# A change to a kernel

A Trainium2 kernel in Tile. Each change is traced through the code before it is run; then its result is given, and at the end why.

## The reference

~~~python
import numpy as np
import jax
import jax.numpy as jnp
def _softmax(x, axis=-1):
    return jax.nn.softmax(x, axis=axis)
def _gelu(x):
    return jax.nn.gelu(x, approximate=True)
def _silu(x):
    return jax.nn.silu(x)
def _sigmoid(x):
    return jax.nn.sigmoid(x)
def _layernorm(x, axis=-1, eps=1e-05):
    m = jnp.mean(x, axis=axis, keepdims=True)
    v = jnp.var(x, axis=axis, keepdims=True)
    return (x - m) / jnp.sqrt(v + eps)
def _scatter_add(tgt, idx, src, axis=0):
    return tgt.at[idx].add(src)
def _segment_sum(src, seg, n):
    return jax.ops.segment_sum(src, seg, n)
kernel_name = 'mk_cond_resid_d2_seqx_r2_fb6e60'
def setup_inputs(seed: int=0):
    np.random.seed(seed)
    _w = jnp.asarray
    def _rec_inputs():
        import jax
        import jax.numpy as jnp
        _rk = jax.random.key(seed)
        x = -0.000125 + 0.9999 * jax.random.normal(jax.random.fold_in(_rk, 1), (8, 512, 512), jnp.float32)
        _lenS = 512 - jax.random.randint(jax.random.fold_in(_rk, 7), (8,), 0, max(1, 512 // 4) + 1, jnp.int32)
        _lenS2 = 512 - jax.random.randint(jax.random.fold_in(_rk, 8), (8,), 0, max(1, 512 // 4) + 1, jnp.int32)
        cond_1024 = -0.00493535 + 1.00056 * jax.random.normal(jax.random.fold_in(_rk, 11), (8, 512), jnp.float32)
        return (x, cond_1024)
    x, cond_1024 = _rec_inputs()
    def _L0_cond_setup():
        import jax, jax.numpy as jnp
        import numpy as np
        N, T, D, H = (64, 256, 512, 512)
        def lstm_scan(x, h0, Wx, Wh, b):
            xW = jnp.einsum('ntd,dg->ntg', x, Wx) + b
            Hdim = h0.shape[1]
            c0 = jnp.zeros_like(h0)
            def step(carry, xw_t):
                prev_h, prev_c = carry
                a = xw_t + prev_h @ Wh
                i = jax.nn.sigmoid(a[:, :Hdim])
                f = jax.nn.sigmoid(a[:, Hdim:2 * Hdim])
                o = jax.nn.sigmoid(a[:, 2 * Hdim:3 * Hdim])
                g = jnp.tanh(a[:, 3 * Hdim:])
                next_c = f * prev_c + i * g
                next_h = o * jnp.tanh(next_c)
                return ((next_h, next_c), next_h)
            _, hs = jax.lax.scan(step, (h0, c0), jnp.swapaxes(xW, 0, 1))
            return jnp.swapaxes(hs, 0, 1)
        key = jax.random.key(seed)
        k1, k2, k3, k4 = jax.random.split(key, 4)
        x = jax.random.normal(k1, (N, T, D), dtype=jnp.float32)
        h0 = jax.random.normal(k2, (N, H), dtype=jnp.float32)
        Wx = jax.random.normal(k3, (D, 4 * H), dtype=jnp.float32) / np.sqrt(D)
        Wh = jax.random.normal(k4, (H, 4 * H), dtype=jnp.float32) / np.sqrt(H)
        b = jnp.zeros((4 * H,), dtype=jnp.float32)
        return {'x': x, 'h0': h0, 'Wx': Wx, 'Wh': Wh, 'b': b}
    _L0_cond_all = _L0_cond_setup()
    _L0_cond_in = {k: v for k, v in _L0_cond_all.items() if k in ('Wx', 'Wh', 'b')}
    del _L0_cond_all
    def _L1_cond_setup():
        import jax, jax.numpy as jnp
        import numpy as np
        key = jax.random.key(seed)
        ks = jax.random.split(key, 8)
        B, L, D, N, K = (4, 2048, 512, 64, 4)
        return {'x': jax.random.normal(ks[0], (B, L, D), dtype=jnp.float32), 'conv_w': jax.random.normal(ks[1], (K, 1, D), dtype=jnp.float32) * 0.1, 'conv_b': jnp.zeros((D,), dtype=jnp.float32), 'Wp': jax.random.normal(ks[2], (D, 2 * N), dtype=jnp.float32) * (1.0 / np.sqrt(D)), 'bp': jnp.zeros((2 * N,), dtype=jnp.float32), 'Ws': jax.random.normal(ks[3], (D, N), dtype=jnp.float32) * (1.0 / np.sqrt(D)), 'bs': jnp.zeros((N,), dtype=jnp.float32), 'A_log': jax.random.normal(ks[4], (N,), dtype=jnp.float32) * 0.02, 'dt_log': jax.random.normal(ks[5], (N,), dtype=jnp.float32) * 0.02, 'Wo': jax.random.normal(ks[6], (N, D), dtype=jnp.float32) * (1.0 / np.sqrt(N)), 'bo': jnp.zeros((D,), dtype=jnp.float32)}
    _L1_cond_all = _L1_cond_setup()
    _L1_cond_in = {k: v for k, v in _L1_cond_all.items() if k in ('conv_b', 'Wp', 'bp', 'Ws', 'bs', 'A_log', 'dt_log', 'Wo', 'bo')}
    del _L1_cond_all
    return {'x': x, 'cond_1024': cond_1024, 'L0_cond_Wx': _L0_cond_in['Wx'], 'L0_cond_Wh': _L0_cond_in['Wh'], 'L0_cond_b': _L0_cond_in['b'], 'L1_cond_conv_b': _L1_cond_in['conv_b'], 'L1_cond_Wp': _L1_cond_in['Wp'], 'L1_cond_bp': _L1_cond_in['bp'], 'L1_cond_Ws': _L1_cond_in['Ws'], 'L1_cond_bs': _L1_cond_in['bs'], 'L1_cond_A_log': _L1_cond_in['A_log'], 'L1_cond_dt_log': _L1_cond_in['dt_log'], 'L1_cond_Wo': _L1_cond_in['Wo'], 'L1_cond_bo': _L1_cond_in['bo']}
def reference(x, cond_1024, L0_cond_Wx, L0_cond_Wh, L0_cond_b, L1_cond_conv_b, L1_cond_Wp, L1_cond_bp, L1_cond_Ws, L1_cond_bs, L1_cond_A_log, L1_cond_dt_log, L1_cond_Wo, L1_cond_bo):
    import jax
    import jax.numpy as jnp
    def _L0_cond_ref(x, h0, Wx, Wh, b):
        import jax, jax.numpy as jnp
        import numpy as np
        N, T, D, H = (64, 256, 512, 512)
        def lstm_scan(x, h0, Wx, Wh, b):
            xW = jnp.einsum('ntd,dg->ntg', x, Wx) + b
            Hdim = h0.shape[1]
            c0 = jnp.zeros_like(h0)
            def step(carry, xw_t):
                prev_h, prev_c = carry
                a = xw_t + prev_h @ Wh
                i = jax.nn.sigmoid(a[:, :Hdim])
                f = jax.nn.sigmoid(a[:, Hdim:2 * Hdim])
                o = jax.nn.sigmoid(a[:, 2 * Hdim:3 * Hdim])
                g = jnp.tanh(a[:, 3 * Hdim:])
                next_c = f * prev_c + i * g
                next_h = o * jnp.tanh(next_c)
                return ((next_h, next_c), next_h)
            _, hs = jax.lax.scan(step, (h0, c0), jnp.swapaxes(xW, 0, 1))
            return jnp.swapaxes(hs, 0, 1)
        return lstm_scan(x, h0, Wx, Wh, b)
    def _L1_cond_ref(x, conv_w, conv_b, Wp, bp, Ws, bs, A_log, dt_log, Wo, bo):
        import jax, jax.numpy as jnp
        import numpy as np
        B, L, D = x.shape
        K = conv_w.shape[0]
        N = Ws.shape[1]
        x_pad = jnp.pad(x, ((0, 0), (K - 1, 0), (0, 0)))
        conv = conv_b + sum((x_pad[:, k:k + L, :] * conv_w[k, 0] for k in range(K)))
        proj = conv @ Wp + bp
        B_t = jax.nn.softplus(proj[..., :N])
        C_t = jnp.tanh(proj[..., N:])
        u = x @ Ws + bs
        A = -jax.nn.softplus(A_log)
        dt = jax.nn.softplus(dt_log)
        decay = 1.0 + dt * A
        def step(state, inputs):
            u_t, b_t, c_t = inputs
            state = decay * state + dt * b_t * u_t
            return (state, c_t * state)
        init = jnp.zeros((B, N), dtype=x.dtype)
        xs = tuple((jnp.swapaxes(a, 0, 1) for a in (u, B_t, C_t)))
        _, ys = jax.lax.scan(step, init, xs, unroll=4)
        y = jnp.swapaxes(ys, 0, 1)
        return y @ Wo + bo
    x = x + _L0_cond_ref(x, cond_1024, L0_cond_Wx, L0_cond_Wh, L0_cond_b)
    x = x + _L1_cond_ref(x, cond_1024[:, None, :], L1_cond_conv_b, L1_cond_Wp, L1_cond_bp, L1_cond_Ws, L1_cond_bs, L1_cond_A_log, L1_cond_dt_log, L1_cond_Wo, L1_cond_bo)
    return x
_drawn_inputs = setup_inputs
def setup_inputs(seed=0):
    import zlib
    import numpy as np
    out = dict(_drawn_inputs(seed))
    spreads = {'L0_cond_b': (0.0, 0.1),
     'L1_cond_conv_b': (0.0, 0.1),
     'L1_cond_bp': (0.0, 0.1),
     'L1_cond_bs': (0.0, 0.1),
     'L1_cond_bo': (0.0, 0.1)}
    factors = {'L1_cond_A_log': 6.591, 'L1_cond_dt_log': 4.592}
    for name, (base, spread) in spreads.items():
        noise = np.random.default_rng([zlib.crc32(name.encode()), seed]).standard_normal(out[name].shape)
        drawn = base * np.exp(spread * noise) if base else spread * noise
        out[name] = jnp.asarray(drawn.astype(out[name].dtype))
    for name, factor in factors.items():
        out[name] = (out[name] * factor).astype(out[name].dtype)
    return out
~~~

## The kernel

This version passes the check below. Lines that stand in the diff are not repeated here, as marked.

~~~python
from contextlib import ExitStack
import concourse.bass as bass
import concourse.tile as tile
from concourse import mybir
from concourse.masks import make_identity
from concourse._compat import with_exitstack
F16 = mybir.dt.float16
F32 = mybir.dt.float32
I32 = mybir.dt.int32
AF = mybir.ActivationFunctionType
ALU = mybir.AluOpType
AX = mybir.AxisListType
PSUM = bass.MemoryType.PSUM
# ... lines 14 to 37 stand in the diff
        self.free = {i: -10 for i in range(len(banks))}
    def add(self, eng, fn, deps=(), after=-1, gap=1, take=None, give=None, cost=1):
        k = self.n
        self.n += 1
        self.q[eng].append((k, fn, tuple(d for d in deps if d is not None), after, gap, take, give, cost))
        return k
    def _try(self, eng, step):
        q = self.q[eng]
        if not q:
            return 0
        k, fn, deps, after, gap, take, give, cost = q[0]
        if step is not None and step <= after:
            return 0
        for d in deps:
            if d not in self.done or (step is not None and self.done[d] + gap > step):
                return 0
        if take is not None:
            ok = [i for i, f in self.free.items() if step is None or f < step]
            if not ok:
                return 0
            i = min(ok, key=lambda i: self.free[i])
            take["i"], take["b"] = i, self.banks[i]
            del self.free[i]
        q.pop(0)
        fn()
        self.done[k] = -10 if step is None else step
        if give is not None:
            self.free[give["i"]] = self.done[k]
# ... lines 66 to 79 stand in the diff
    NBLK = T // BLK
    l1blocks = [(i * BLK, BLK, 0) for i in range(NBLK - 1)] + [(T - 32, 16, 4), (T - 16, 8, 4), (T - 8, 8, 2)]
    v, s, pe, sp = nc.vector, nc.scalar, nc.tensor, nc.sync
    cp = ctx.enter_context(tc.tile_pool(name="cp", bufs=1))
# ... lines 84 to 95 stand in the diff
        t = cp.tile(list(src.shape), F32, name=name)
        q.dma_start(t, src)
        return t
    def load_x(n, t0=0, t1=BLK):
# ... lines 100 to 141 stand in the diff
            v.memset(gate[h][i], 0.0)
    hln2 = cp.tile([128, 1], F32, name="hln2")
    v.memset(hln2, LN2 / 2)
    half = cp.tile([128, 1], F32, name="half")
    v.memset(half, 0.5)
    def softplus_act(a, e, x):
        s.activation(e, a, AF.Exp, scale=-1.0)
        s.activation(a, a, AF.Tanh, scale=0.5, bias=hln2[0:64])
        s.activation(x, a, AF.Square, scale=-0.5, bias=half[0:64])
    def softplus_dve(a, e, x, r, p):
        return [lambda: v.tensor_scalar(p, x, SC4[4], SC4[3], op0=ALU.mult, op1=ALU.add),
                lambda: v.scalar_tensor_tensor(e, a, 1.0, e, op0=ALU.add, op1=ALU.mult),
                lambda: v.tensor_tensor(p, p, x, op=ALU.mult),
                lambda: v.scalar_tensor_tensor(p, p, SC4[2], x, op0=ALU.add, op1=ALU.mult),
                lambda: v.scalar_tensor_tensor(p, p, SC4[1], x, op0=ALU.add, op1=ALU.mult),
                lambda: v.scalar_tensor_tensor(p, p, SC4[0], e, op0=ALU.add, op1=ALU.mult),
                lambda: v.tensor_tensor(r, r, p, op=ALU.add)]
    dect = {}
    for L in sorted(set(L for _, L, _ in l1blocks)):
        dect[L] = cp.tile([64, NB, L], F32, name=f"dect{L}")
# ... lines 162 to 169 stand in the diff
    dt = sp2[3][:, 1:2]
    dec = cp.tile([64, 1], F32, name="dec")
    decay = [lambda: v.tensor_scalar(sp2[3], al2, 0.0, None, op0=ALU.max), *softplus_dve(*sp2),
             lambda: v.tensor_tensor(dec, sp2[3][:, 0:1], dt, op=ALU.mult),
# ... lines 174 to 284 stand in the diff
        last = fl.add("pl", lambda k=k: pe.matmul(bk0["b"][:, 0:1], wp[:, k], cb[:, k:k + 1], start=k == 0, stop=k == 3),
                      take=bk0 if k == 0 else None)
    fl.add("al", lambda: s.activation(bpc, bk0["b"][:, 0:1], AF.Identity, bias=bp), deps=(last,), gap=0, give=bk0)
# ... lines 288 to 306 stand in the diff
        N = L * NB
        A = t0 + L - 1
        X, Xp = x2b[i % 3], x2b[(i + 2) % 3]
        H0 = 7 * NB
        Lp = l1blocks[i - 1][1] if i else 0
        p1 = hist[-1] if i else {}
        p2 = hist[-2] if i > 1 else {}
        me = {}
# ... lines 315 to 321 stand in the diff
            halo = fl.add("al", lambda: s.activation(X[:, :, 0:H0], Xp[:, :, Lp * NB:Lp * NB + H0], AF.Copy),
                          deps=(p1["x2"], free), after=A)
        x2 = []
# ... lines 325 to 331 stand in the diff
        cvd = {}
        for j in range(8):
            for k in range(pk, 4):
                def f(k=k, j=j):
                    src = X[:, k, j * NB:j * NB + N]
                    if j:
                        v.scalar_tensor_tensor(cv[:, k, 0:N], src, cond[:, k, j:j + 1], cv[:, k, 0:N],
                                               op0=ALU.mult, op1=ALU.add)
                    elif pk:
                        s.activation(cv[:, k, 0:N], src, AF.Copy, scale=cond[:, k, 0:1])
                    else:
                        s.activation(cv[:, k, 0:N], src, AF.Identity, bias=cb[:, k:k + 1], scale=cond[:, k, 0:1])
                deps = (halo, x2[k], p1.get("proj")) if j == 0 else (cvd[k],) if j == 1 else ()
                cvd[k] = fl.add("dve" if j else "al", f, after=A, deps=deps, cost=cost)
        bk = {}
        for k in range(4):
            def f(k=k, bk=bk):
                pe.matmul(bk["b"][0:64, 0:N], ws[:, k], X[:, k, H0:H0 + N], start=k == 0, stop=k == 3)
            last = fl.add("pl", f, deps=(x2[k], p2.get("u")), after=A, take=bk if k == 0 else None, cost=unit)
        fl.add("al", lambda bk=bk: s.activation(u[:, 0:N], bk["b"][0:64, 0:N], AF.Identity, bias=bs),
               deps=(last,), gap=0, give=bk)
        bk = {}
        mms = [(wpj[:, j, k], X[:, k, j * NB:j * NB + N], (halo, x2[k])) for k in range(pk) for j in range(8)]
        mms += [(wp[:, k], cv[:, k, 0:N], (cvd[k],)) for k in range(pk, 4)]
        for m, (w_, r_, deps) in enumerate(mms):
            def f(m=m, w_=w_, r_=r_, bk=bk):
                pe.matmul(bk["b"][:, 0:N], w_, r_, start=m == 0, stop=m == len(mms) - 1)
            last = fl.add("pl", f, deps=deps, after=A, take=None if m else bk, cost=unit)
        me["proj"] = last
        b = bpc if pk else bp
        def act1(bk=bk):
            s.activation(ab[:, 0:N], bk["b"][0:64, 0:N], AF.Abs, bias=b[0:64])
            s.activation(rl[:, 0:N], bk["b"][0:64, 0:N], AF.Relu, bias=b[0:64])
        def act2(bk=bk):
            softplus_act(ab[:, 0:N], e[:, 0:N], x[:, 0:N])
            s.activation(C[:, 0:N], bk["b"][64:128, 0:N], AF.Tanh, bias=b[64:128])
        last = fl.add("al2", act1, deps=(last, p2.get("wo")), gap=0)
        last = fl.add("al2", act2, deps=(last, p1.get("y")), give=bk)
        for f in softplus_dve(ab[:, 0:N], e[:, 0:N], x[:, 0:N], rl[:, 0:N], w[:, 0:N]):
            fl.add("d2", f, deps=(last,), cost=cost)
        def tb(a):
            return a[:, 0:N].rearrange("p (t b) -> p t b", b=NB)
        def bt(a):
            return a[:, 0:N].rearrange("p (b t) -> p t b", b=NB)
        me["u"] = fl.add("d2", lambda: v.scalar_tensor_tensor(bt(e), tb(rl), dt, tb(u), op0=ALU.mult, op1=ALU.mult),
                         cost=cost)
        fl.add("d2", lambda: v.scalar_tensor_tensor(bt(e)[:, 0], carry, dec, bt(e)[:, 0],
                                                    op0=ALU.mult, op1=ALU.add), cost=0.3)
        fl.add("d2", lambda: v.tensor_tensor_scan(w[:, 0:N], dect[L].rearrange("p b t -> p (b t)"), e[:, 0:N], 0.0,
                                                  op0=ALU.mult, op1=ALU.add), cost=cost)
        fl.add("d2", lambda: v.tensor_copy(carry, bt(w)[:, L - 1]), cost=0.2)
        me["y"] = y = fl.add("d2", lambda: v.tensor_tensor(tb(C), tb(C), bt(w), op=ALU.mult), cost=cost)
        kb = min(2 * NT // N, 4)
        for k0 in range(0, 4, kb):
            bk = {}
            for k in range(k0, k0 + kb):
                def f(k=k, bk=bk):
                    pe.matmul(bk["b"][:, k % kb * N:k % kb * N + N], wo[:, k], C[:, 0:N], start=True, stop=True)
                me["wo"] = last = fl.add("pl2", f, deps=(y,), take=None if k % kb else bk, cost=unit)
            for k in range(k0, k0 + kb):
                def g(k=k, bk=bk):
                    v.scalar_tensor_tensor(o[:, k, 0:N], bk["b"][:, k % kb * N:k % kb * N + N], bo[:, k:k + 1],
                                           X[:, k, H0:H0 + N], op0=ALU.add, op1=ALU.add)
# ... lines 395 to 425 stand in the diff
            v.transpose(self.Z[:, 6:8].rearrange("p g r -> p (g r)"), self.P[:, 192:256])
        def a(self):
            o = self.o
            v.tensor_tensor(self.zp[:, 0:48].rearrange("p (g b) -> p g b", b=8),
                            self.Z[:, 0:6, o:o + 8], self.Z[:, 0:6, o + 8:o + 16], op=ALU.add)
        def b(self):
            o = self.o
# ... lines 433 to 453 stand in the diff
            v.tensor_tensor(self.hf, r8(self.G1), r8(self.tc), op=ALU.mult)
        def l(self):
# ... lines 456 to 509 stand in the diff
    dummy(TAILD)
    while nl1 < len(l1blocks):
        add_l1(nl1, *l1blocks[nl1])
        nl1 += 1
    fl.drain(("al2", "d2", "d2", "d2", "pl", "pl", "dve", "al"))
    fl.drain()
    assert not any(fl.q.values())
    ms.__exit__(None, None, None)
def layout(x, cond, Wx, Wh, b, cb, Wp, bp, Ws, bs, Al, dl, Wo, bo):
    import numpy as np
# ... lines 520 to 539 stand in the diff
    import numpy as np
    return np.ascontiguousarray(o.reshape(4, 32, 4, T, 8).transpose(4, 3, 0, 2, 1).reshape(8, T, 512))
def kernel(x, cond_1024, L0_cond_Wx, L0_cond_Wh, L0_cond_b, L1_cond_conv_b, L1_cond_Wp, L1_cond_bp,
           L1_cond_Ws, L1_cond_bs, L1_cond_A_log, L1_cond_dt_log, L1_cond_Wo, L1_cond_bo):
    import numpy as _np
    import concourse.bacc as _bacc
    import concourse.tile as _tile
    from concourse import mybir as _mybir
    from concourse.bass_utils import run_bass_kernel_spmd as _run
    ins = layout(*(_np.asarray(a) for a in (
        x, cond_1024, L0_cond_Wx, L0_cond_Wh, L0_cond_b, L1_cond_conv_b, L1_cond_Wp, L1_cond_bp,
        L1_cond_Ws, L1_cond_bs, L1_cond_A_log, L1_cond_dt_log, L1_cond_Wo, L1_cond_bo)))
    T = x.shape[1]
    nc = _bacc.Bacc("TRN2", target_bir_lowering=False, num_devices=1)
    arrays, args = {}, []
    for name, a in ins.items():
        arrays[f"in_{name}_dram"] = a
        args.append(nc.dram_tensor(f"in_{name}_dram", a.shape, _mybir.dt.from_np(a.dtype), kind="ExternalInput").ap())
    args.append(nc.dram_tensor("out_0_dram", (128, 4, T, 8), F32, kind="ExternalOutput").ap())
    with _tile.TileContext(nc) as tc:
        lstm_conv_ssm_kernel(tc, *args)
    r = _run(nc, [arrays], core_ids=[0])
    return unlayout(r.results[0]["out_0_dram"], T)
~~~

## The check

Each version is built for the chip and then run in the instruction-level simulator with its race detector on. The run must end, and the outputs must be finite and agree with the reference within bounds. A version can fail by a data race, a semaphore race, a deadlock, NaN or inf, wrong values, a read of memory that it has not written, or a refusal by the build. The simulator fills memory that was never written with NaN and refuses most reads of bytes that still belong to an earlier tile. Tile gives a tile its slot at its first write; tiles of one tag take their slots in the order in which the code first writes them, while other ready work may be reordered; a deadlock over slots is found when the kernel is built.

## Change 1, to the kernel above

~~~diff
--- before.py
+++ after.py
@@ -14,24 +14,17 @@
 NB = 8
 BLK = 32
 NT = BLK * NB
-XB = 16
-NX = XB * NB
-ZS = 128.0
 EXP1 = float(1 << 23)
-ORDER = (
-    "f TA tA aA P bA gA oA vA cA jA kA TB iA mA aB tB gB pA lA bB vB cB oB kB E jB mB iB lB pB f P f",
-    "TA tA aA gA bA TB vA aB cA oA gB tB jA kA bB vB iA oB mA pA cB lA jB kB E mB iB pB lB f")
-PE_ORDER = (((0, 0), (0, 1), (0, 2), (0, 3), (1, 0), (1, 1), (1, 2), (1, 3)),
-            ((1, 0), (1, 1), (0, 0), (0, 1), (0, 2), (0, 3), (1, 2), (1, 3)))
-PE_ROOM = (4, 8)
-LAST = 3
-DUMMY = (6, 12)
+FMAX = 65504.0
+ORDER = "TA tA aA gA bA TB vA oA aB gB cA jA tB kA bB oB vB pA mA iA jB cB lA kB pB iB mB lB f f E"
+PE_ORDER = ((0, 0), (0, 1), (1, 0), (0, 2), (0, 3), (1, 1), (1, 2), (1, 3))
+DUMMY = 4
 TAILD = 14
 LN2 = 0.6931471805599453
 SC4 = (0.50000000196943715, 0.16666578983769903, 0.10006213430882915, 0.06990354708447671, 0.07043664317052891)
 class Filler:
     def __init__(self, banks):
-        self.q = {q: [] for q in ("pe", "act", "pl2", "d2", "al2", "pl", "dve", "al", "sp")}
+        self.q = {q: [] for q in ("po", "xa", "xd", "pl2", "d2", "al2", "pl", "dve", "al", "sp")}
         self.done = {}
         self.n = 0
         self.banks = banks
@@ -66,14 +59,14 @@
         return cost
     def pop(self, eng, step):
         return self._try(eng, step)
-    def drain(self, engs=("pe", "act", "al2", "d2", "d2", "d2", "pl2", "pl2", "pl", "pl", "dve", "al", "sp"),
+    def drain(self, engs=("po", "xa", "xd", "al2", "d2", "d2", "d2", "pl2", "pl2", "pl", "pl", "dve", "al", "sp"),
               upto=None):
         def more(e):
             return self.q[e] and (upto is None or self.q[e][0][0] <= upto)
         while any([more(e) and self._try(e, None) for e in engs]):
             pass
 @with_exitstack
-def lstm_conv_ssm_kernel(ctx: ExitStack, tc: tile.TileContext, xT, condT, wx, wh, bgp, cbp, wpp, bpp,
+def lstm_conv_ssm_kernel(ctx: ExitStack, tc: tile.TileContext, xT, condT, wx, wh, brow, cbp, wpp, bpp,
                          wsp, bsp, alogp, dtlogp, wop, bop, outT):
     nc = tc.nc
     T = xT.shape[2]
@@ -84,12 +77,18 @@
     st = ctx.enter_context(tc.tile_pool(name="st", bufs=2))
     pp = ctx.enter_context(tc.tile_pool(name="pp", bufs=1, space=PSUM))
     xbuf = [cp.tile([128, 4, NT], F32, name=f"x{i}") for i in range(4)]
-    wx_sb = cp.tile([128, 4, 16, 128], F32, name="wx_sb")
-    whh = cp.tile([128, 4, 4, 512], F16, name="whh")
-    whl = cp.tile([128, 4, 4, 512], F16, name="whl")
-    xw2 = cp.tile([128, 2, XB // 2, 16, 32], F32, name="xw2")
-    xw = [cp.tile([128, XB // 2, 16, 32], F32, name="xw0"), xw2[:, 0], xw2[:, 1]]
-    wraw = xw2.rearrange("p a m g r -> p (a m g r)").rearrange("p (k q c) -> p k q c", k=4, q=4)
+    wb = [[cp.tile([128, 4, 4, 512], F16, name=f"w{m}{p}") for p in "hl"] for m in "hx"]
+    wraw = cp.tile([128, 8, 2048], F32, name="wraw")
+    def carve(slot, off, shape, parts=128):
+        n = 1
+        for d in shape:
+            n *= d
+        a = wraw[0:parts, slot, off:off + n]
+        if len(shape) == 2:
+            a = a.rearrange("p (a b) -> p a b", a=shape[0])
+        elif len(shape) == 3:
+            a = a.rearrange("p (a b c) -> p a b c", a=shape[0], b=shape[1])
+        return a
     ms = tc.manual_schedule()
     ms.__enter__()
     def const(src, name, q=sp):
@@ -100,42 +99,47 @@
         if n < NBLK:
             sp.dma_start(xbuf[n % 4][:, :, t0 * NB:t1 * NB],
                          xT[:, :, n * BLK + t0:n * BLK + t1, :].rearrange("p k t b -> p k (t b)"))
-    cond, bg = const(condT, "cond", s), const(bgp, "bg", s)
-    al2 = cp.tile([64, 2], F32, name="al2")
-    s.dma_start(al2[:, 0:1], alogp)
-    s.dma_start(al2[:, 1:2], dtlogp)
-    whc = [(k, 0, 4) for k in range(3)] + [(3, 0, 2), (3, 2, 4)]
-    for k, q0, q1 in whc:
-        sp.dma_start(wraw[:, k, q0:q1], wh[:, k, q0:q1])
-    load_x(0, 0, XB)
-    for g in range(0, 16, 4):
-        sp.dma_start(wx_sb[:, :, g:g + 4], wx[:, :, g:g + 4])
-    load_x(0, XB, BLK)
+    seq = [(m, k) for k in range(4) for m in range(2)]
+    for c, (m, k) in enumerate(seq):
+        for q in range(2):
+            sp.dma_start(wraw[:, c, 1024 * q:1024 * q + 1024],
+                         (wh, wx)[m][:, k, 2 * q:2 * q + 2].rearrange("p q c -> p (q c)"))
+        if c == 0:
+            cond = const(condT, "cond", s)
+            braw = cp.tile([64, 512], F32, name="braw")
+            nc.gpsimd.memset(braw, 0.0)
+            s.dma_start(braw[0:4], brow)
+            s.dma_start(braw[32:36], brow)
+            al2 = cp.tile([64, 2], F32, name="al2")
+            s.dma_start(al2[:, 0:1], alogp)
+            s.dma_start(al2[:, 1:2], dtlogp)
+        if c == 1:
+            load_x(0, 0, 16)
+    load_x(0, 16, BLK)
     load_x(1)
     cb, wp, bp = const(cbp, "cb"), const(wpp, "wp"), const(bpp, "bp")
     ws, bs, wo, bo = const(wsp, "ws"), const(bsp, "bs"), const(wop, "wo"), const(bop, "bo")
     hb = [cp.tile([128, 4, BLK, NB], F32, name=f"hb{i}") for i in range(2)]
     stat = [cp.tile([128, 4, 32], F16, name=f"stat{i}") for i in range(2)]
-    gate = [[cp.tile([128, 96], F32, name=f"gate{h}{i}") for i in range(2)] for h in range(2)]
+    xs = [cp.tile([128, 4, BLK // 2, 32], F16, name=f"xs{i}") for i in range(2)]
+    xc = cp.tile([128, 4, NT], F32, name="xc")
+    gate = [[cp.tile([128, 128], F32, name=f"gate{h}{i}") for i in range(2)] for h in range(2)]
     x2b = [cp.tile([128, 4, 7 * NB + NT], F32, name=f"x2b{i}") for i in range(3)]
     hpb = [[pp.tile([128, 512], F32, name=f"hp{h}{i}") for i in range(2)] for h in range(2)]
     hp = [[t[:, 0:256] for t in r] for r in hpb]
-    zp = [pp.tile([128, 96], F32, name=f"zp{i}") for i in range(2)]
+    zp = [pp.tile([128, 64], F32, name=f"zp{i}") for i in range(2)]
     fps = [pp.tile([128, 2 * NT], F32, name=f"fps{i}") for i in range(2)]
-    lps = fps[0]
     ident = cp.tile([128, 128], F32, name="ident")
     make_identity(nc, ident)
-    for t in (xw[0], *x2b):
+    bmov = cp.tile([128, 512], F16, name="bmov")
+    nc.gpsimd.memset(bmov, 0.0)
+    bst = cp.tile([128, 4, 32], F16, name="bst")
+    v.memset(bst, 0.0)
+    for j in range(2):
+        v.scalar_tensor_tensor(bst[:, :, 16 * j:16 * j + 8], ident[:, 0:4].unsqueeze(2).to_broadcast([128, 4, 8]), 2048.0,
+                               ident[:, 32:36].unsqueeze(2).to_broadcast([128, 4, 8]), op0=ALU.mult, op1=ALU.add)
+    for t in x2b:
         nc.gpsimd.memset(t, 0.0)
-    ones = cp.tile([1, 128], F32, name="ones")
-    v.memset(ones, 1.0)
-    floor = cp.tile([1, 2], F32, name="floor")
-    v.memset(floor[:, 0:1], 128.0)
-    v.memset(floor[:, 1:2], float(2.0 ** -20))
-    zst = cp.tile([128, 128], F16, name="zst")
-    zmov = cp.tile([128, 256], F16, name="zmov")
-    v.memset(zst, 0.0)
-    v.memset(zmov, 0.0)
     for i in range(2):
         v.memset(stat[i], 0.0)
         for h in range(2):
@@ -162,8 +166,6 @@
         v.memset(dect[L], 0.0)
     carry = cp.tile([64, NB], F32, name="carry")
     v.memset(carry, 0.0)
-    shm = cp.tile([128, 16], F32, name="shm")
-    v.memset(shm, 0.0)
     sp2 = [cp.tile([64, 2], F32, name=f"sp2{i}") for i in range(5)]
     s.activation(sp2[0], al2, AF.Abs)
     softplus_act(*sp2[0:3])
@@ -174,111 +176,130 @@
              lambda: v.tensor_scalar(dec, dec, -1.0, 1.0, op0=ALU.mult, op1=ALU.add)]
     for d in dect.values():
         decay.append(lambda d=d: v.tensor_scalar(d[:, :, 1:], d[:, :, 1:], dec, None, op0=ALU.add))
-    mw = cp.tile([128, 5], F32, name="mw")
-    mc = cp.tile([128, 4], F32, name="mc")
-    m2 = cp.tile([128, 2], F32, name="m2")
-    for i, (k, q0, q1) in enumerate(whc):
-        v.tensor_reduce(mw[:, i:i + 1], wraw[:, k, q0:q1].rearrange("p q c -> p (q c)"), AX.X, ALU.max,
-                        apply_absolute_value=True)
-        if i == 0:
-            for n in range(4):
-                v.tensor_reduce(mc[:, n:n + 1], cond[:, n], AX.X, ALU.max, apply_absolute_value=True)
-            v.tensor_reduce(m2[:, 1:2], mc, AX.X, ALU.max)
-    v.tensor_reduce(m2[:, 0:1], mw, AX.X, ALU.max)
+    s2 = cp.tile([128, 8, 2], F32, name="s2")
+    sq = cp.tile([128, 8], F32, name="sq")
+    SW = cp.tile([128, 8, 2], F32, name="sw")
+    SX = cp.tile([128, 8], F32, name="sx")
+    RH = cp.tile([128, 4], F32, name="rh")
+    shm = cp.tile([128, 4, 8], F32, name="shm")
+    junk = cp.tile([128, 1024], F16, name="junk")
+    wpart = lambda w, g: w.rearrange("p (q h c) -> p q h c", h=2, c=256)[:, :, :, 64 * (g == 0):64 + 192 * (g == 0)]
+    CLS = (0, 1)
+    def norm(c):
+        for q in range(2):
+            s.activation(junk, wraw[:, c, 1024 * q:1024 * q + 1024], AF.Square, accum_out=s2[:, c, q:q + 1])
+    def scales(c):
+        m, k = seq[c]
+        i = slice(c, c + 1)
+        v.tensor_tensor(sq[:, i], s2[:, c, 0:1], s2[:, c, 1:2], op=ALU.add)
+        v.tensor_single_scalar(sq.bitcast(I32)[:, i], sq.bitcast(I32)[:, i], 0x7F000000, op=ALU.bitwise_and)
+        for j in range(2):
+            v.tensor_scalar(SW.bitcast(I32)[:, c, j:j + 1], sq.bitcast(I32)[:, i], -0.5, (196 - j) * EXP1,
+                            op0=ALU.mult, op1=ALU.add)
+        v.tensor_scalar(SX.bitcast(I32)[:, i], SW.bitcast(I32)[:, c, 0:1], -1.0, 254 * EXP1, op0=ALU.mult, op1=ALU.add)
+        if m == 0:
+            v.tensor_scalar(SX[:, i], SX[:, i], 32768.0, None, op0=ALU.min)
+            v.tensor_scalar(shm[:, k], SX[:, i].to_broadcast([128, 8]), 0.5, None, op0=ALU.mult)
+            v.tensor_scalar(RH.bitcast(I32)[:, k:k + 1], SX.bitcast(I32)[:, i], -1.0, 254 * EXP1,
+                            op0=ALU.mult, op1=ALU.add)
+    def hi(eng, c, g, q=slice(0, 4)):
+        m, k = seq[c]
+        dst = wpart(wb[m][0][:, k].rearrange("p q c -> p (q c)"), g)[:, q]
+        src = wpart(wraw[:, c], g)[:, q]
+        sc = SW[:, c, 1 - g:2 - g]
+        if eng is s:
+            s.activation(dst, src, AF.Copy, scale=sc)
+        else:
+            eng.tensor_scalar(dst, src, sc, None, op0=ALU.mult)
+    def lo(c, g):
+        m, k = seq[c]
+        for h in range(2):
+            w = [wpart(wb[m][p][:, k].rearrange("p q c -> p (q c)"), g)[:, :, h] for p in range(2)]
+            v.scalar_tensor_tensor(w[1], wpart(wraw[:, c], g)[:, :, h], SW[:, c, 1 - g:2 - g], w[0],
+                                   op0=ALU.mult, op1=ALU.subtract)
+    def split(eng, c, src, dst, tmp):
+        eng.tensor_scalar(tmp, src, SX[:, c:c + 1], None, op0=ALU.mult)
+        eng.tensor_scalar(tmp, tmp, FMAX, -FMAX, op0=ALU.min, op1=ALU.max)
+        eng.tensor_copy(dst[0], tmp)
+        eng.tensor_tensor(dst[1], tmp, dst[0], op=ALU.subtract)
+    def x_parts(n, k, t0=0, t1=BLK):
+        pr = lambda a: a[:, k, t0 * NB:t1 * NB].rearrange("p (m j b) -> p m j b", j=2, b=NB)
+        st_ = xs[n % 2][:, k, t0 // 2:t1 // 2].rearrange("p m (j r) -> p m j r", j=2)
+        return pr(xbuf[n % 4]), pr(xc), (st_[:, :, :, 0:8], st_[:, :, :, 8:16])
+    def stationary(eng, c):
+        m, k = seq[c]
+        if m:
+            src, tmp, dst = x_parts(0, k, 0, 12)
+        else:
+            src, tmp, dst = cond[:, k], xc[:, k, 248:256], (stat[0][:, k, 0:8], stat[0][:, k, 8:16])
+        split(eng, c, src, dst, tmp)
     def warm(n, w):
         for _ in range(n):
-            pe.matmul(hpb[1][1][:, 0:256], ident, w, start=True, stop=True)
-    warm(5, wraw[:, 2, 0, 0:256])
-    for i in range(2):
-        pe.transpose(lps[0:1, 128 * i:128 * i + 128], m2[:, i:i + 1], ident)
-    warm(2, wraw[:, 3, 0, 0:256])
-    eb = cp.tile([1, 2], F32, name="eb")
-    v.tensor_reduce(eb, lps[0:1, 0:256].rearrange("p (i f) -> p i f", i=2), AX.X, ALU.max)
-    v.tensor_tensor(eb, eb, floor, op=ALU.max)
-    v.tensor_single_scalar(eb.bitcast(I32), eb.bitcast(I32), 0x7F800000, op=ALU.bitwise_and)
-    pe.matmul(lps[:, 0:2], ones, eb, start=True, stop=True)
-    scl = cp.tile([128, 9], F32, name="scl")
-    si = scl.bitcast(I32)
-    SW, SC, SWH, SH, S1, S1H, R0, INV0, RH = (scl[:, i:i + 1] for i in range(9))
-    v.tensor_scalar(si[:, 0:2], lps.bitcast(I32)[:, 0:2], -1.0, 267 * EXP1, op0=ALU.mult, op1=ALU.add)
-    v.tensor_scalar(SWH, SW, 0.5, None, op0=ALU.mult)
-    v.tensor_scalar(si[:, 3:4], si[:, 0:1], -1.0, 260 * EXP1, op0=ALU.mult, op1=ALU.add)
-    v.tensor_scalar(SH, SH, float(2.0 ** 13), None, op0=ALU.min)
-    v.tensor_scalar(shm, shm, SH, None, op0=ALU.add)
-    v.tensor_tensor(S1H, SW, SH, op=ALU.mult)
-    bgs = cp.tile([128, 16], F32, name="bgs")
-    v.tensor_scalar(bgs, bg, S1H, None, op0=ALU.mult)
-    v.tensor_scalar(S1, S1H, 2.0, None, op0=ALU.mult)
+            pe.matmul(fps[1][:, 0:256], ident, w, start=True, stop=True)
+    def bias_mm(P, h):
+        for q in range(4):
+            pe.matmul(hp[h][P % 2][32 * q:32 * q + 32, :], bst[:, q], bmov[:, 256 * h:256 * h + 256],
+                      start=True, stop=False, tile_position=(0, 32 * q), skip_group_check=True)
+    def x_mm(P, h, ks):
+        S = xs[P // (BLK // 2) % 2]
+        for k in ks:
+            for W in wb[1]:
+                for q in range(4):
+                    pe.matmul(hp[h][P % 2][32 * q:32 * q + 32, :], S[:, k, P % (BLK // 2)],
+                              W[:, k, q, 256 * h:256 * h + 256],
+                              start=False, stop=False, tile_position=(0, 32 * q), skip_group_check=True)
+    def h_mm(t, h, ks):
+        S = stat[t % 2]
+        o = 16 * (t % 2)
+        for k in ks:
+            for wi, W in enumerate(wb[0]):
+                for q in range(4):
+                    pe.matmul(hp[h][(t // 2) % 2][32 * q:32 * q + o + 16, :], S[:, k, 0:o + 16],
+                              W[:, k, q, 256 * h:256 * h + 256],
+                              start=False, stop=(k == 3 and wi == 1),
+                              tile_position=(0, 32 * q), skip_group_check=True)
+    b2 = cp.tile([64, 512], F32, name="b2")
+    for g, f in ((0, 0.5), (1, 1.0)):
+        w = [a.rearrange("p (h c) -> p h c", c=256)[:, :, 64 * (g == 0):64 + 192 * (g == 0)] for a in (b2, braw)]
+        nc.gpsimd.tensor_scalar(w[0], w[1], f, None, op0=ALU.mult)
+    nc.gpsimd.tensor_scalar(bmov[0:64], b2, 1.0 / 2048, None, op0=ALU.mult)
+    v.scalar_tensor_tensor(bmov[32:64], bmov[32:64], -2048.0, b2[32:64], op0=ALU.mult, op1=ALU.add)
     for h in range(2):
-        v.tensor_scalar(bgs[:, 8 * h + 4:8 * h + 6], bg[:, 8 * h + 4:8 * h + 6], S1, None, op0=ALU.mult)
-    def xw_bank(gb):
-        return hpb[gb // 8][gb // 4 % 2][:, gb % 4 * NX:gb % 4 * NX + NX]
-    def xw_out(m, gb, src):
-        dst = xw[m % 3].rearrange("p m g (j r) -> p m g j r", j=2)[:, :, gb, :, 0:NB]
-        src = src.rearrange("p (m j b) -> p m j b", j=2, b=NB)
-        s.activation(dst, src, AF.Identity, bias=bgs[:, gb:gb + 1], scale=S1 if gb % 8 in (4, 5) else S1H)
-    def pairT(t, h):
-        v.transpose(hp[h][(t // 2) % 2], xw[t // XB % 3][:, t % XB // 2, 8 * h:8 * h + 8, :]
-                    .rearrange("p g r -> p (g r)"))
-    wcols = ((0, 128, SWH), (128, 192, SW), (192, 256, SWH))
-    wpart = lambda w, h, c: w.rearrange("p k q c -> p (k q) c")[:, :, 256 * h + c[0]:256 * h + c[1]]
-    x00 = xw[0][:, 0, :, 0:NB]
-    def split_hi(h, n):
-        c = wcols[n]
-        s.activation(wpart(whh, h, c), wpart(wraw, h, c), AF.Copy, scale=c[2])
-    def split_lo(h, n):
-        c = wcols[n]
-        v.scalar_tensor_tensor(wpart(whl, h, c), wpart(wraw, h, c), c[2], wpart(whh, h, c),
-                               op0=ALU.mult, op1=ALU.subtract)
-    def xw_mm(b):
-        for gb in range(4 * b, 4 * b + 4):
-            for kc in range(4):
-                pe.matmul(xw_bank(gb), wx_sb[:, kc, gb], xbuf[0][:, kc, 0:NX], start=kc == 0, stop=kc == 3)
-    def xw_ev(b):
-        for gb in range(4 * b, 4 * b + 4):
-            xw_out(0, gb, xw_bank(gb))
-    def seed(h):
-        zero(h)
-        v.tensor_scalar(x00[:, 8 * h:8 * h + 8], x00[:, 8 * h:8 * h + 8], R0, None, op0=ALU.mult)
-        pairT(0, h)
-    def zero(h):
-        for i in range(2):
-            pe.matmul(hp[h][i], zst, zmov, start=True, stop=True)
-    for n in range(3):
-        split_hi(0, n)
-    v.tensor_scalar(stat[0][:, :, 0:8], cond, SC, None, op0=ALU.mult)
-    v.scalar_tensor_tensor(stat[0][:, :, 8:16], cond, SC, stat[0][:, :, 0:8], op0=ALU.mult, op1=ALU.subtract)
-    v.tensor_scalar(si[:, 8:9], si[:, 3:4], -1.0, 253 * EXP1, op0=ALU.mult, op1=ALU.add)
-    v.tensor_tensor(R0, SC, RH, op=ALU.mult)
-    v.tensor_tensor(INV0, SC, SW, op=ALU.mult)
-    v.tensor_scalar(si[:, 7:8], si[:, 7:8], -1.0, 254 * EXP1, op0=ALU.mult, op1=ALU.add)
-    for n in range(3):
-        split_lo(0, n)
-    c = wcols[0]
-    v.tensor_scalar(wpart(whh, 1, c), wpart(wraw, 1, c), c[2], None, op0=ALU.mult)
-    xw_mm(0)
-    xw_ev(0)
-    for n in (1, 2):
-        split_hi(1, n)
-    xw_mm(1)
-    xw_ev(1)
-    for n in range(3):
-        split_lo(1, n)
-    xw_mm(2)
-    xw_ev(2)
-    seed(0)
-    xw_mm(3)
-    xw_ev(3)
-    for i in range(2):
-        nc.gpsimd.memset(xw2[:, i], 0.0)
-    cv = cp.tile([128, 4, NT], F32, name="l1cv")
-    e, w, x = (cp.tile([64, NT], F32, name="l1" + nm) for nm in "ewx")
-    lt = [[cp.tile([64, NT], F32, name=f"l1{nm}{i}") for nm in ("u", "ab", "rl", "C")]
-          + [cp.tile([128, 4, NT], F32, name=f"l1o{i}")] for i in range(2)]
+        bias_mm(0, h)
+    for c, (m, k) in enumerate(seq):
+        norm(c)
+        warm(DUMMY, wraw[:, c, 1024:1280])
+        scales(c)
+        if c:
+            for g in CLS:
+                lo(c - 1, g)
+        if c < 7:
+            if m:
+                hi(nc.gpsimd, c, 0)
+                hi(nc.gpsimd, c, 1)
+            else:
+                hi(s, c, 0)
+                hi(nc.gpsimd, c, 1)
+            stationary(nc.gpsimd, c)
+        else:
+            hi(nc.gpsimd, c, 1)
+            hi(s, c, 0, slice(0, 2))
+            hi(v, c, 0, slice(2, 4))
+            stationary(v, c)
+            for g in CLS:
+                lo(c, g)
+    for k in range(4):
+        for h in range(2):
+            h_mm(0, h, (k,))
+        for h in range(2):
+            x_mm(0, h, (k,))
+    cv = carve(0, 0, (4, NT))
+    e, w, x = (carve(0, 1024 + 256 * i, (NT,), 64) for i in range(3))
+    lt = [[carve(1, 1024 * i + 256 * j, (NT,), 64) for j in range(4)] + [carve(2, 1024 * i, (4, NT))] for i in range(2)]
     fl = Filler(fps)
     for f in decay:
         fl.add("dve", f)
-    wpj = cp.tile([128, 8, 4, 128], F32, name="wpj")
+    wpj = wraw[:, 3:5].rearrange("p s c -> p (s c)").rearrange("p (j k c) -> p j k c", j=8, k=4)
     bpc = cp.tile([128, 1], F32, name="bpc")
     bk0 = {}
     for k in range(4):
@@ -288,19 +309,18 @@
     for k in range(4):
         for j in range(8):
             fl.add("al", lambda k=k, j=j: s.activation(wpj[:, j, k], wp[:, k], AF.Copy, scale=cond[:, k, j:j + 1]))
-    def add_xw(m, after):
-        n, c0 = m * XB // BLK, m * XB % BLK * NB
-        for gb in range(16):
-            bk = {}
-            for kc in range(4):
-                def mm(gb=gb, kc=kc, bk=bk):
-                    pe.matmul(bk["b"][:, 0:NX], wx_sb[:, kc, gb], xbuf[n % 4][:, kc, c0:c0 + NX],
-                              start=kc == 0, stop=kc == 3)
-                last = fl.add("pe", mm, after=after, take=bk if kc == 0 else None)
-            def ev(gb=gb, bk=bk):
-                xw_out(m, gb, bk["b"][:, 0:NX])
-            xwlast[m] = fl.add("act", ev, deps=(last,), after=after, gap=0, give=bk)
-    xwlast = {}
+    xlast = {}
+    def add_x(n, t0=0, after=-1):
+        for k in range(4):
+            src, tmp, dst = x_parts(n, k, t0)
+            c = 2 * k + 1
+            def f(src=src, tmp=tmp, c=c):
+                nc.gpsimd.tensor_scalar(tmp, src, SX[:, c:c + 1], None, op0=ALU.mult)
+                nc.gpsimd.tensor_scalar(tmp, tmp, FMAX, -FMAX, op0=ALU.min, op1=ALU.max)
+            a = fl.add("po", f, deps=(xlast.get((n - 1, k)),), after=after)
+            a = fl.add("xa", lambda tmp=tmp, dst=dst: s.activation(dst[0], tmp, AF.Copy), deps=(a,), after=after)
+            xlast[n, k] = fl.add("xd", lambda tmp=tmp, dst=dst: v.tensor_tensor(dst[1], tmp, dst[0], op=ALU.subtract),
+                                 deps=(a,), after=after)
     hist = []
     def add_l1(i, t0, L, pk):
         n, r0 = divmod(t0, BLK)
@@ -315,7 +335,7 @@
         hist.append(me)
         u, ab, rl, C, o = lt[i % 2]
         unit, cost = max(N / 128, 1), N / 300 + 0.15
-        kk = max(k for k in (1, 2, 4) if k * N <= NT)
+        kk = 1
         free = hist[-4].get("out") if i > 2 else None
         halo = None
         if i:
@@ -325,7 +345,7 @@
         for k in range(0, 4, kk):
             def f(k=k):
                 v.scalar_tensor_tensor(X[:, k:k + kk, H0:H0 + N],
-                                       hb[n % 2][:, k:k + kk, r0:r0 + L, :].rearrange("p k t b -> p k (t b)"), RH,
+                                       hb[n % 2][:, k:k + kk, r0:r0 + L, :].rearrange("p k t b -> p k (t b)"), RH[:, k:k + 1],
                                        xbuf[n % 4][:, k:k + kk, r0 * NB:r0 * NB + N], op0=ALU.mult, op1=ALU.add)
             x2 += [fl.add("dve", f, deps=(free,), after=A, cost=kk * cost)] * kk
         me["x2"] = x2[-1]
@@ -395,31 +415,21 @@
                 me["out"] = fl.add("d2", g, deps=(last,), gap=0, give=bk if k == k0 + kb - 1 else None, cost=cost)
         fl.add("sp", lambda: sp.dma_start(outT[:, :, t0:t0 + L, :].rearrange("p k t b -> p k (t b)"), o[:, :, 0:N]),
                deps=(me["out"],))
-    add_xw(1, -1)
-    def h_mm(t, h, ks):
-        S = stat[t % 2]
-        o = 16 * (t % 2)
-        for k in ks:
-            for wi, W in enumerate((whh, whl)):
-                for q in range(4):
-                    pe.matmul(hp[h][(t // 2) % 2][32 * q:32 * q + o + 16, :], S[:, k, 0:o + 16],
-                              W[:, k, q, 256 * h:256 * h + 256],
-                              start=False, stop=(k == 3 and wi == 1),
-                              tile_position=(0, 32 * q), skip_group_check=True)
+    add_x(0, 12)
     class Chain:
         def __init__(self, t, half):
             h = half
-            self.inv = INV0 if t == 0 else 1.0 / ZS
             self.o = 16 * (t % 2)
             self.S = stat[(t + 1) % 2][:, 2 * h:2 * h + 2, 16 - self.o:32 - self.o]
             self.G, self.Gn = gate[h][t % 2], gate[h][(t + 1) % 2]
             self.P, self.zp = hp[h][(t // 2) % 2], zp[h]
             self.hf = hb[(t // BLK) % 2][:, 2 * h:2 * h + 2, t % BLK, :]
+            self.shm = shm[:, 2 * h:2 * h + 2].rearrange("p k b -> p (k b)")
             self.Z = st.tile([128, 8, 32], F32, tag=f"Z{h}", name=f"Z{t}_{h}")
             self.zo = st.tile([128, 16], F32, tag=f"zo{h}", name=f"zo{t}_{h}")
             self.u = st.tile([128, 2, 16], F32, tag=f"u{h}", name=f"u{t}_{h}")
             self.G1 = st.tile([128, 16], F32, tag=f"G1{h}", name=f"G1{t}_{h}")
-            self.tc = zp[h][:, 80:96]
+            self.tc = st.tile([128, 16], F32, tag=f"tc{h}", name=f"tc{t}_{h}")
         def T(self):
             v.transpose(self.Z[:, 0:6].rearrange("p g r -> p (g r)"), self.P[:, 0:192])
         def t(self):
@@ -433,21 +443,20 @@
             v.tensor_tensor(self.zo.rearrange("p (g b) -> p g b", b=8),
                             self.Z[:, 6:8, o:o + 8], self.Z[:, 6:8, o + 8:o + 16], op=ALU.add)
         def g(self):
-            s.activation(self.G[:, 0:48], self.zp[:, 0:48], AF.Tanh, scale=self.inv)
+            s.activation(self.G[:, 0:48], self.zp[:, 0:48], AF.Tanh)
         def o_(self):
-            s.activation(self.G[:, 48:64], self.zo, AF.Tanh, scale=self.inv)
+            s.activation(self.G[:, 48:64], self.zo, AF.Tanh)
         def v(self):
-            v.scalar_tensor_tensor(self.u, self.G[:, 0:32].rearrange("p (a s) -> p a s", a=2), 1.0,
-                                   self.G[:, 32:96].rearrange("p (a s) -> p a s", a=2)[:, :, 0:16],
-                                   op0=ALU.add, op1=ALU.mult)
+            v.scalar_tensor_tensor(self.u, self.G[:, 16:48].rearrange("p (a s) -> p a s", a=2), 1.0,
+                                   self.G.rearrange("p (a s) -> p a s", a=2)[:, :, 0:16], op0=ALU.add, op1=ALU.mult)
         def c(self):
-            v.scalar_tensor_tensor(self.zp[:, 64:80], self.u[:, 1], 0.5, self.u[:, 0], op0=ALU.mult, op1=ALU.add)
+            v.scalar_tensor_tensor(self.zp[:, 48:64], self.u[:, 1], 0.5, self.u[:, 0], op0=ALU.mult, op1=ALU.add)
         def k(self):
-            s.activation(self.tc, self.zp[:, 64:80], AF.Tanh, scale=0.5)
+            s.activation(self.tc, self.zp[:, 48:64], AF.Tanh, scale=0.5)
         def p(self):
-            s.activation(self.Gn[:, 64:80], self.zp[:, 64:80], AF.Copy)
+            s.activation(self.Gn[:, 64:80], self.zp[:, 48:64], AF.Copy)
         def j(self):
-            v.scalar_tensor_tensor(self.G1, self.G[:, 48:64], 1.0, shm, op0=ALU.add, op1=ALU.mult)
+            v.scalar_tensor_tensor(self.G1, self.G[:, 48:64], 1.0, self.shm, op0=ALU.add, op1=ALU.mult)
         def i(self):
             v.tensor_tensor(self.S[:, :, 0:8], r8(self.G1), r8(self.tc), op=ALU.mult)
         def m(self):
@@ -456,54 +465,45 @@
             v.tensor_tensor(self.S[:, :, 8:16], self.hf, self.S[:, :, 0:8], op=ALU.subtract)
     def dummy(n):
         for _ in range(n):
-            pe.matmul(fps[min(fl.free)][:, 0:256], whl[:, 0, 0, 0:128], whh[:, 0, 0, 0:256], start=True, stop=True)
+            pe.matmul(fps[min(fl.free)][:, 0:256], wb[0][1][:, 0, 0, 0:128], wb[0][0][:, 0, 0, 0:256], start=True, stop=True)
     def r8(a):
         return a.rearrange("p (k b) -> p k b", b=8)
     nl1 = 0
     for t in range(T):
         n, r = divmod(t, BLK)
-        if t % XB == XB - 2:
-            nxt = t // XB + 1
-            fl.drain(("pe", "act"), upto=xwlast.get(nxt, -1))
-            assert nxt not in xwlast or xwlast[nxt] in fl.done
-        if t % XB == 0 and t + 2 * XB < T:
-            add_xw(t // XB + 2, t - 1)
         if r == 0:
             assert all(h["x2"] in fl.done for h, (b0, *_) in zip(hist, l1blocks) if b0 < t - BLK)
             load_x(n + 2)
+            if n + 1 < NBLK:
+                add_x(n + 1, 0, t)
         if nl1 < len(l1blocks) and l1blocks[nl1][0] + l1blocks[nl1][1] <= t:
             add_l1(nl1, *l1blocks[nl1])
             nl1 += 1
-        for h, k in PE_ORDER[t % 2]:
-            if (t, h, k) == (0, 1, 0):
-                seed(1)
-            h_mm(t, h, (k,))
-        room = PE_ROOM[t % 2] + LAST * (t >= T - XB)
-        for _ in range(4):
-            room -= fl.pop("pe", t)
-        while room >= 1:
+        if t:
+            for h, k in PE_ORDER:
+                h_mm(t, h, (k,))
+        P = t // 2 + 1
+        if 2 * P < T:
+            assert P < 6 or all( xlast[2 * P // BLK, k] in fl.done for k in range(4))
+            bias_mm(P, t % 2)
+            x_mm(P, t % 2, range(4))
+        room = 1 if 2 * P < T else 4
+        while room > 0:
             cost = fl.pop("pl2", t) or fl.pop("pl", t)
             room -= cost
             if not cost:
                 break
-        if room > PE_ROOM[t % 2] - 4 and fl.free:
-            dummy(DUMMY[t % 2])
+        fl.pop("po", t)
         ch = {"A": Chain(t, 0), "B": Chain(t, 1)}
-        np = 0
-        for op in ORDER[t % 2].split():
+        for op in ORDER.split():
             if op == "f":
                 left = 1
                 while left > 0.3:
-                    got = fl.pop("d2", t) or fl.pop("dve", t)
+                    got = fl.pop("xd", t) or fl.pop("d2", t) or fl.pop("dve", t)
                     left -= got or 1
             elif op == "E":
-                fl.pop("act", t)
                 for _ in range(2):
-                    fl.pop("al2", t) or fl.pop("al", t)
-            elif op == "P":
-                if t + 2 < T:
-                    pairT(t + 2, np)
-                np += 1
+                    fl.pop("xa", t) or fl.pop("al2", t) or fl.pop("al", t)
             else:
                 getattr(ch[op[1]], "o_" if op[0] == "o" else op[0])()
         fl.pop("sp", t)
@@ -520,20 +520,20 @@
     def rows(w):
         w = w.reshape(4, 4, 32, -1)
         return np.ascontiguousarray(w.transpose(0, 2, 1, 3).reshape(128, 4, -1))
-    order = [0, 0, 1, 1, 3, 3, 2, 2] * 2
+    order = [3, 3, 0, 0, 1, 1, 2, 2] * 2
     chunk = [0, 1] * 4 + [2, 3] * 4
     T = x.shape[1]
     gx = rows(Wx).reshape(128, 4, 4, 4, 4, 32)
     gh = rows(Wh).reshape(128, 4, 4, 4, 4, 32)
     gb = b.reshape(4, 4, 4, 32)
-    wx = np.stack([gx[:, :, g, :, k, :].reshape(128, 4, 128) for g, k in zip(order, chunk)], 2)
+    wx = np.stack([gx[:, :, g, :, k, :] for g, k in zip(order, chunk)], 3).reshape(128, 4, 4, 512)
     wh = np.stack([gh[:, :, g, :, k, :] for g, k in zip(order, chunk)], 3).reshape(128, 4, 4, 512)
-    bb = np.stack([gb[g, :, k, :].reshape(128) for g, k in zip(order, chunk)], 1)
+    bb = np.stack([gb[g, :, k, :] for g, k in zip(order, chunk)], 1).reshape(4, 512)
     xT = rows(x.transpose(2, 1, 0).reshape(512, T * 8)).reshape(128, 4, T, 8)
     cT = rows(cond.T)
     wo = Wo.reshape(64, 4, 4, 32).transpose(0, 2, 1, 3).reshape(64, 4, 128)
     c1 = lambda a: np.ascontiguousarray(a.reshape(-1, 1))
-    d = dict(xT=xT, condT=cT, wx=wx, wh=wh, bg=bb, cb=rows(cb)[:, :, 0], wp=rows(Wp), bp=c1(bp),
+    d = dict(xT=xT, condT=cT, wx=wx, wh=wh, brow=bb, cb=rows(cb)[:, :, 0], wp=rows(Wp), bp=c1(bp),
              ws=rows(Ws), bs=c1(bs), alog=c1(Al), dtlog=c1(dl), wo=wo, bo=rows(bo)[:, :, 0])
     return {k: np.ascontiguousarray(a) for k, a in d.items()}
 def unlayout(o, T):
~~~

### Trace

**Step 1. Hunks in order.**
- Constants: `XB`, `ZS` and the two-phase `ORDER`/`PE_ORDER` go. There is one `ORDER`, one `PE_ORDER` and a new `FMAX`. Filler queues become `po`, `xa`, `xd`.
- Tiles: `wx_sb`, `whh`, `whl` and `xw*` go. `wb` is four f16 [128,4,4,512] tiles, `wraw` is [128,8,2048] f32, and `carve` makes views.
- Loads: chunks go to `wraw[:, c]`. `braw` is new.
- New `xs`, `xc`, `bmov`, `bst`; `gate` becomes 128 wide, `zp` 64 wide.
- Scales become per row and chunk: `SW`, `SX`, `RH`, `shm`.
- Start-up: `bias_mm`, `x_mm`, `h_mm`, split loop. L1 scratch and `wpj` live in `wraw`.
- `add_x` replaces `add_xw`; `kk = 1`; `RH[:, k:k + 1]`.
- Chain: `inv` removed, cell state at `zp[:, 48:64]`, `tc` in SBUF.
- Main loop: bias and x products go straight into the next pair's bank. Host layout reordered.

**Step 2. Space.** In bytes per partition: `xbuf` 16384, `wb` 65536, `wraw` 65536 (sum 147456); constants with `braw` about 7400; `hb` 8192, `stat` 512, `xs` 8192, `xc` 4096, `gate` 2048, `x2b` 14976; `ident`, `bmov`, `bst` 1792; `dect` 1792; `junk` and `b2` 4096; small tiles about 700; `st` 5376. That is about 206600 against the roughly 208 KiB (212992) that the Trainium skill's SBUF page gives. It fits by about 6 KiB. PSUM holds four `hpb`, two `zp` and two `fps`, eight banks.

**Step 3. Are the carved views disjoint and written first?** `cv` is slot 0, 0–1023; `e,w,x` are 1024–1791. `lt` fills slot 1, with `o` in slot 2 at 0 and 1024. `wpj` is slots 3–4: 8·4·128 = 4096 floats. Nothing overlaps. All are views of one tile whose weight reads are emitted earlier, so Tile orders the overwrites. `cv` is first written by the `j == 0` activation, which the `cvd` chain waits for.

**Step 4. Do the scales cancel?** `sq` is a row's sum of squares, masked by `0x7F000000` to an even biased exponent E. `SW` has exponent 196 − j − E/2. With `sq` near 4, E = 128, so `SW` = 2^5 and 2^4. `SX` is 254 minus the j = 0 exponent, giving 2^-5, so the product is 1 for j = 0 and 1/2 for j = 1. These integers are multiples of 2^22 or 2^23 below 2^31, exact in fp32. `hi(c, g)` with g = 0 takes columns 64:256 and j = 1; g = 1 takes 0:64 and j = 0. Host order `[3, 3, 0, 0, 1, 1, 2, 2]` puts the tanh gate first, so full scale falls on it and half scale on the sigmoids. Removing `inv` is consistent. `h` is held as `SX*h` through `shm` = `SX`/2, and `RH` = 1/`SX` per row and k restores it in x2. Chunk k of `hb`, `RH` and `wh` shares the row layout made by `rows`.

**Step 5. Bias.** `bmov` rows 0–3 hold b2/2048 in f16. Rows 32–35 become −2048·hi + b2. `bst` has 2048 at p = q and 1 at p = 32 + q, in columns 0:8 and 16:24. The product is 2048·hi + lo, added in only one of the two rows that `a` sums. Both vector inputs start at partition 32, so the quadrant hazard does not arise.

**Step 6. Is the accumulation valid?** `bias_mm` uses `start=True` on each 32-row quadrant of one bank, covering rows 32q to 32q+31. The PSUM page says that clears exactly that bank and quadrant. Then x adds 32 rows; h adds 16 rows on an even step and 32 on an odd one. On odd steps the first 16 stationary columns of `stat[1]` are the memset zeros, because even-step chains write only 16:32. At t = 0 the last matmul is x with `stop=False`; `last_mm` has no observable effect on hardware, and `skip_group_check=True` stands on it. At t = 0 and 1, `bias_mm(1, 0)` and `bias_mm(1, 1)` prepare bank 1 before t = 2. At t = 2, bank 0 of h = 0 is restarted after t = 1's transposes, which Tile orders.

**Step 7. Chain.** G is g 0:16, i 16:32, f 32:48, o 48:64, 2c 64:80. `G[:, 16:48]` pairs (i,f) with the two 64-wide halves' first 16, (g,2c). `c` gives 2c'; `k` halves it. `ORDER` puts t before b, o before j, c before k, and k and j before i and m, i and m before l, for A and B alike. All are met.

**Step 8. Is x ready?** `add_x(0, 12)`: `po` runs at t = 0–3, `xa` at 1–4, `xd` at 2–5. The assert first bites at t = 10 (P = 6), after t = 5. Pairs 0–5 come from `stationary`, which covers t 0–11. Block 1 is queued at t = 0 and runs by about t = 9; it is needed at t = 30. At t = 32, `add_x(2)` writes `xs[0]`, whose last reader, P = 15, was issued at t = 28 and 29. `xc[:, k]` reuse waits on `xlast[n-1, k]`. `load_x(n + 2)` reuses an `xbuf` slot not read by `add_x(n + 1)`.

**Step 9. Filler throughput.** A full block needs 46 unit vector items and two small ones. There are 64 `f` slots per 32 steps and four `xd`, which suffices. The matrix queue needs 12 items in 32 steps.

**Step 10. Could `min(fl.free)` in `dummy(TAILD)` meet an empty dict?** Both `fps` banks would have to be held after t = 511. Block 448, added at t = 480: x2 at 480–481, cv to 495, wp at 495–498, act2 at 499, d2 from 500, y at 504, wo at 505–508, last output at 508, which gives its bank back. Block 480, added at 496: ws at 499–502, freed at 502; its 32 projection matmuls start at 503 and hold one bank past the end. Block 496 queues behind them. One bank remains free, so the call works. The final `fl.drain()` includes `po`, `xa` and `xd`.

**Step 11. Operands and names.** GpSimd touches only SBUF. Views have at most four dims. `w`, `x` and `e` are rebound to carved views before `add_l1` uses them. `c` is bound as a default in `add_x`. `unsqueeze` and GpSimd's mixed f32/f16 subtract are not illustrated by the printed lines, and the Trainium skill does not forbid them.

**Step 12. Weighing.** No failing line was found. The riskiest access is `x_mm` reading `xs` as fillers rewrite it; the `xlast` assert and the two-buffer rotation close it. The forecast is a pass, with some doubt left for schedule arithmetic and builder checks.

Verdict before the run: it passes the check (chance of passing: 79 in 100).

### Result

The version passed the check.

## Why change 1 passed

A near version produced NaN or inf:

~~~text
NonfiniteError: wraw_72 has 485 nan elements, 1.4801025390625%
~~~

From that version to this one:

~~~diff
--- before.py
+++ after.py
@@ -19,5 +19,5 @@
 ORDER = "TA tA aA gA bA TB vA oA aB gB cA jA tB kA bB oB vB pA mA iA jB cB lA kB pB iB mB lB f f E"
 PE_ORDER = ((0, 0), (0, 1), (1, 0), (0, 2), (0, 3), (1, 1), (1, 2), (1, 3))
-DUMMY = 8
+DUMMY = 4
 TAILD = 14
 LN2 = 0.6931471805599453
@@ -236,5 +236,5 @@
     def warm(n, w):
         for _ in range(n):
-            pe.matmul(fps[1][:, 0:256], w[0][:, 0:128], w[1], start=True, stop=True)
+            pe.matmul(fps[1][:, 0:256], ident, w, start=True, stop=True)
     def bias_mm(P, h):
         for q in range(4):
@@ -269,5 +269,5 @@
     for c, (m, k) in enumerate(seq):
         norm(c)
-        warm(DUMMY, (wraw[:, c].bitcast(F16)[:, 0:256],) * 2)
+        warm(DUMMY, wraw[:, c, 1024:1280])
         scales(c)
         if c:
~~~

The easiest place to break was not the recurrence but the throwaway warm-up product. `warm(DUMMY, wraw[:, c, 1024:1280])` now feeds `pe.matmul(fps[1][:, 0:256], ident, w, start=True, stop=True)`. Both operands are fp32: `ident` comes from `make_identity`, and `w` is 256 loaded weight columns read as the type they were written in, so both are finite.

The near version passed `wraw[:, c].bitcast(F16)[:, 0:256]`, a [128, 256] view of 32768 f16 elements. The message's 485 NaN are 1.4801025390625% of exactly that count, so the view is pinned; which chunk `c` it was, the message does not say.

Half of those elements are the low 16 bits of an fp32 weight. If such bits are taken as uniform, one in 32 has all five f16 exponent bits set, about 512 in all, and nearly all of those are NaN. The high halves of weights this small do not have that exponent.

The deciding rule comes from the message and the code: the simulator refuses NaN in a float operand of a plain matmul, even when the product is never used. That raw fp32 bits form f16 NaN comes from the code. `DUMMY = 8` against `DUMMY = 4` alters only how many products run.

The recurrence rests on `bias_mm` with `start=True` opening each bank and quadrant before `x_mm` and `h_mm` add.

On a chip. No chip run of this version is shown, and a pass in the simulator leaves that open.

The trace in hindsight. Steps 4 to 8 decide the outcome: cancelling scales, one bank opening per pair, and `xs` ready before use. The recount agrees: 46 unit vector items per full block, 12 matrix items, x splits ending at t = 5 against the assert at t = 10, and block 448's last output at 508.

The gap is the warm-up product: step 1 omits it, and no later step tests the operands of `warm`, where the near version failed.

Step 11 rested on the skill's silence; the result settles, for the checker only, that `unsqueeze` and GpSimd's mixed f32/f16 subtract are accepted. The run also settles that step 2's tiles fit, though not the exact total, and that step 10's call finds a free bank.

To carry over. When a change adds or rewrites warm-up matmuls whose result is discarded, check the dtype through which their operands are read. fp32 weights bitcast to f16 contain NaN patterns, and the simulator rejects them even though nothing reads the product.
